# A change to a kernel

A Trainium2 kernel in Tile for eight cores. Each change is traced through the code before it is run; then its result is given, and at the end why.

## The inputs

From the reference program:

~~~python
kernel_name = 'mk_xattn_ffn_d1_seqx_r8_e438d3'
~~~

The reference program's inputs, by name, type and shape, before any split over the cores:

~~~text
x: bfloat16 [64, 64, 128]
ctx_1024: bfloat16 [64, 64, 128]
mask_BxS2_ff1: bfloat16 [64, 64]
L0_xattn_Wq: bfloat16 [128, 128]
L0_xattn_bq: bfloat16 [128]
L0_xattn_Wk: bfloat16 [128, 128]
L0_xattn_bk: bfloat16 [128]
L0_xattn_Wv: bfloat16 [128, 128]
L0_xattn_bv: bfloat16 [128]
L0_xattn_Wo: bfloat16 [128, 128]
L0_xattn_bo: bfloat16 [128]
L0_ffn_gate_w: bfloat16 [128, 8]
L0_ffn_c_fc: bfloat16 [8, 128, 512]
L0_ffn_fc_bias: bfloat16 [8, 1, 512]
L0_ffn_c_proj: bfloat16 [8, 512, 128]
L0_ffn_proj_bias: bfloat16 [8, 1, 128]
~~~

## The kernel

This version passes the check below. Lines that stand in the diff are not repeated here, as marked.

~~~python
import ml_dtypes
import numpy as np
import concourse.bass as bass
from concourse import mybir
BF = mybir.dt.bfloat16
F32 = mybir.dt.float32
U32 = mybir.dt.uint32
AF = mybir.ActivationFunctionType
AL = mybir.AluOpType
AX = mybir.AxisListType
GROUPS = [list(range(8))]
CAP = 1280.0
BIG = 1.0e30
def input_shard_spec():
    ranks = ("core_a", "core_b", "hbm")
    return {
        "x": (ranks, None, None),
        "ctx_1024": (ranks, None, None),
        "mask_BxS2_ff1": (ranks, None),
    }
def _consts():
# ... lines 22 to 32 stand in the diff
    V, S, T, P = nc.vector, nc.scalar, nc.tensor, nc.gpsimd
    x = ins["x"][:, :, :].flatten_outer_dims()
    ctx = ins["ctx_1024"][:, :, :].flatten_outer_dims()
    mask = ins["mask_BxS2_ff1"]
    out = outs[0][:, :, :].flatten_outer_dims()
    wq, wk, wv, wo = (ins["L0_xattn_W" + n] for n in "qkvo")
    bq, bk, bv, bo = (ins["L0_xattn_b" + n] for n in "qkvo")
    gw, cfc, fb = ins["L0_ffn_gate_w"], ins["L0_ffn_c_fc"], ins["L0_ffn_fc_bias"]
    cpj, pb = ins["L0_ffn_c_proj"], ins["L0_ffn_proj_bias"]
    table = nc.inline_tensor(_consts(), name="tbl")
# ... lines 43 to 66 stand in the diff
        w1 = B("w1", [128, 8, 512])
# ... lines 68 to 371 stand in the diff
        for h in range(2):
            nc.sync.dma_start(out=ov[:, h], in_=every[h][:])
~~~

## The check

Each version is built for the chip and then run in the instruction-level simulator with its race detector on. The run must end, and the outputs must be finite and agree with the reference within bounds. A version can fail by a data race, a semaphore race, a deadlock, NaN or inf, wrong values, a read of memory that it has not written, or a refusal by the build. The simulator fills memory that was never written with NaN and refuses most reads of bytes that still belong to an earlier tile. Tile gives a tile its slot at its first write; tiles of one tag take their slots in the order in which the code first writes them, while other ready work may be reordered; a deadlock over slots is found when the kernel is built.

## Change 1, to the kernel above

~~~diff
--- before.py
+++ after.py
@@ -22,11 +22,14 @@
     p = np.arange(128)
     eye = np.eye(128)
     upper = (p[:, None] < p[None, :]).astype(np.float32)
+    negi = -((p[:, None] % 64) == np.arange(64)[None, :]).astype(np.float32)
+    c = np.arange(64)
+    blk = (((c[None, :] % 32) // 16 == c[None, :] // 32) & ((c[None, :] % 16) // 8 == p[:, None] // 64)).astype(np.float32)
     head = ((p[:, None] % 32) // 8 == np.arange(4)[None, :]).astype(np.float32)
     iota = np.tile(np.arange(8)[None, :], (128, 1))
     ind = ((p[:, None] % 32) == np.arange(8)[None, :]).astype(np.float32)
     tri = (p[:, None] < np.arange(8)[None, :]).astype(np.float32)
-    table = np.concatenate([eye, -eye, upper, head, iota, ind, tri], axis=1)
+    table = np.concatenate([eye, head, iota, ind, tri, negi, blk, upper], axis=1)
     return np.ascontiguousarray(table).astype(ml_dtypes.bfloat16)
 def kernel(tc, ins, outs):
     nc = tc.nc
@@ -43,24 +46,20 @@
     with (
         tc.sbuf_pool(name="sb", bufs=1) as sb,
         tc.psum_pool(name="psw", bufs=2) as psw,
-        tc.psum_pool(name="psy", bufs=2) as psy,
-        tc.psum_pool(name="psm", bufs=2) as psm,
+        tc.psum_pool(name="psn", bufs=4) as psn,
+        tc.manual_schedule(),
     ):
-        def W(name, dt=F32, shape=(128, 2, 512)):
-            return psw.tile(list(shape), dt, name=name, tag="w")
-        def Y(name, shape=(128, 512), dt=F32):
-            return psy.tile(list(shape), dt, name=name, tag="y")
-        def M(name, shape=(128, 512), dt=F32):
-            return psm.tile(list(shape), dt, name=name, tag="m")
+        def W(name, shape=(128, 2, 512)):
+            return psw.tile(list(shape), F32, name=name, tag="w")
+        def N(name, shape=(128, 512), dt=F32):
+            return psn.tile(list(shape), dt, name=name, tag="n")
         def B(name, shape, dt=BF):
             return sb.tile(list(shape), dt, name=name)
-        S.preload_act_table_set("natural_log_exp_and_others")
         ctxn = B("ctx_nat", [128, 4, 128])
         xs = B("xs", [128, 4, 128])
         K = B("consts", [128, 412])
         wks, wqs, wvs, wos = (B("w" + n, [128, 128]) for n in "kqvo")
-        bcol = B("bcol", [128, 4])
-        bob = B("bo_bc", [128, 128])
+        brow = B("brow", [1, 4, 128])
         msk = B("msk", [8, 64])
         gws, gwb = B("gw", [128, 8]), B("gwb", [128, 8])
         pbs = B("pb", [8, 128])
@@ -68,304 +67,383 @@
         w1b = B("w1b", [128, 8, 512])
         w1c = B("w1c", [128, 8, 512])
         w2 = B("w2", [128, 8, 4, 128])
+        warm = B("warm", [128, 512])
+        V.memset(warm[:], 0.0)
         nc.sync.dma_start(out=ctxn[:], in_=ctx.rearrange("(t p) d -> p t d", p=128))
         S.dma_start(out=K[:], in_=table[:, :])
         nc.sync.dma_start(out=xs[:].rearrange("p (h s) d -> p h (s d)", h=2),
                           in_=x.rearrange("(h p s) d -> p h (s d)", h=2, s=2))
         S.dma_start(out=wks[:], in_=wk[:, :])
         nc.sync.dma_start(out=wqs[:], in_=wq[:, :])
-        S.dma_start(out=wvs[:], in_=wv[:, :])
-        def col(ap):
-            return ap[:].unsqueeze(1)
-        P.dma_start(out=bcol[:, 0:1], in_=col(bk))
-        P.dma_start(out=bcol[:, 1:2], in_=col(bq))
+        S.preload_act_table_set("natural_log_exp_and_others")
+        P.dma_start(out=brow[:, 0], in_=bk[:].unsqueeze(0))
+        P.dma_start(out=brow[:, 1], in_=bq[:].unsqueeze(0))
         P.dma_start(out=msk[:], in_=mask[:, :])
-        P.dma_start(out=bob[:], in_=bo[:].unsqueeze(0).to_broadcast([128, 128]))
-        P.dma_start(out=bcol[:, 2:3], in_=col(bv))
-        nc.sync.dma_start(out=wos[:], in_=wo[:, :])
+        nc.sync.dma_start(out=wvs[:], in_=wv[:, :])
+        P.dma_start(out=brow[:, 2], in_=bv[:].unsqueeze(0))
         nc.sync.dma_start(out=w1[:, 0:4], in_=cfc[0:4, :, :].rearrange("e d h -> d e h"))
         nc.sync.dma_start(out=w1b[:, 0:4], in_=cfc[0:4, 127, :].unsqueeze(0).to_broadcast([128, 4, 512]))
+        nc.sync.dma_start(out=wos[:], in_=wo[:, :])
         nc.sync.dma_start(out=w1[:, 4:8], in_=cfc[4:8, :, :].rearrange("e d h -> d e h"))
         nc.sync.dma_start(out=w1b[:, 4:8], in_=cfc[4:8, 127, :].unsqueeze(0).to_broadcast([128, 4, 512]))
         nc.sync.dma_start(out=w1c[127:128], in_=fb[:, :, :].rearrange("e o h -> o e h"))
-        P.dma_start(out=gws[:], in_=gw[:, :])
-        P.dma_start(out=gwb[:], in_=gw[127, :].unsqueeze(0).to_broadcast([128, 8]))
-        P.dma_start(out=pbs[:], in_=pb[:, 0, :])
-        for q in range(4):
-            nc.sync.dma_start(out=w2[:, 2 * q:2 * q + 2].rearrange("p e c d -> p (e c) d"),
-                              in_=cpj[2 * q:2 * q + 2, :, :].rearrange("e (c p) d -> p (e c) d", p=128))
-        ident, negi, upper = K[:, 0:128], K[:, 128:256], K[:, 256:384]
-        hm, iota8, ind8, tri8 = K[:, 384:388], K[:, 388:396], K[:, 396:404], K[:, 404:412]
+        ident, hm, iota8 = K[:, 0:128], K[:, 128:132], K[:, 132:140]
+        ind8, tri8, negi = K[:, 140:148], K[:, 148:156], K[:, 156:220]
+        blk, upper = K[:, 220:284], K[:, 284:412]
         ones = B("ones", [128, 128])
         onesf = B("onesf", [8, 128], F32)
         epst = B("eps", [128, 1], F32)
         mhalf = B("mhalf", [128, 2], F32)
-        vb = B("vb", [128, 8, 8, 18])
+        vb = B("vb", [128, 8, 4, 2, 32])
+        indE = B("indE", [128, 8, 64])
         xt = B("xt", [128, 4, 128])
+        hmf = B("hmf", [128, 4], F32)
+        selc = B("selc", [8, 1], F32)
         V.memset(epst[:], 1e-5)
         V.memset(ones[:], 1.0)
+        P.memset(vb[:], 0.0)
+        P.tensor_copy(indE[:], ind8.unsqueeze(2).to_broadcast([128, 8, 64]))
+        P.dma_start(out=brow[:, 3], in_=bo[:].unsqueeze(0))
+        P.dma_start(out=gws[:], in_=gw[:, :])
+        P.dma_start(out=gwb[:], in_=gw[127, :].unsqueeze(0).to_broadcast([128, 8]))
+        P.dma_start(out=pbs[:], in_=pb[:, 0, :])
+        P.memset(xt[:, :, 127:128], 1.0)
         P.memset(onesf[:], 1.0)
         P.memset(mhalf[:], -0.5)
-        P.memset(vb[:], 0.0)
-        P.memset(vb[0:64, :, :, 8:9], 1.0)
-        P.memset(vb[64:128, :, :, 17:18], 1.0)
-        P.memset(xt[:, :, 127:128], 1.0)
-        xb = B("xb", [128, 4, 128], F32)
-        hmf = B("hmf", [128, 4], F32)
-        bqs = B("bqs", [128, 1], F32)
-        bkf = B("bkf", [128, 1], F32)
-        bvf = B("bvf", [128, 1], F32)
-        selc = B("selc", [8, 1], F32)
+        for q in range(4):
+            nc.sync.dma_start(out=w2[:, 2 * q:2 * q + 2].rearrange("p e c d -> p (e c) d"),
+                              in_=cpj[2 * q:2 * q + 2, :, :].rearrange("e (c p) d -> p (e c) d", p=128))
         pid = V.partition_id()
-        V.tensor_copy(hmf[:], hm)
-        ctxT = B("ctxT", [128, 512])
-        tp = M("ctxT_ps", dt=BF)
-        for t in range(4):
-            T.transpose(tp[:, t * 128:(t + 1) * 128], ctxn[:, t], ident)
-        S.activation(ctxT[:], tp[:], AF.Copy)
-        kp = M("k_ps")
-        T.matmul(kp[:], wks[:], ctxT[:], start=True, stop=True)
-        kT = B("kT", [128, 512])
-        V.tensor_copy(bkf[:], bcol[:, 0:1])
-        S.activation(kT[:], kp[:], AF.Identity, bias=bkf[:, 0:1])
-        Kx = B("Kx", [128, 8, 4, 64])
-        for j in range(4):
-            V.tensor_scalar(Kx[:, :, j], kT[:].rearrange("p (b k) -> p b k", b=8), hmf[:, j:j + 1], None, op0=AL.mult)
+        wp = N("warm_ps")
+        def keep_warm(n):
+            for _ in range(n):
+                T.matmul(wp[:], warm[:, 0:128], warm[:], start=True, stop=True)
+        keep_warm(8)
         st = B("st", [128, 4, 6], F32)
         mv = B("mv", [128, 4, 2], F32)
         rs = B("rs", [128, 4], F32)
+        lnv = B("lnv", [128, 4], F32)
+        xh = B("xh", [128, 4, 128])
+        ctxT = [B(f"ctxT{h}", [128, 256]) for h in range(2)]
+        kT = [B(f"kT{h}", [128, 256]) for h in range(2)]
+        Kx = [B(f"Kx{h}", [128, 4, 4, 64]) for h in range(2)]
+        xT = [B(f"xT{h}", [128, 256]) for h in range(2)]
+        qT = [B(f"qT{h}", [128, 4, 64]) for h in range(2)]
+        V.tensor_copy(hmf[:], hm)
+        V.tensor_copy(selc[:], tri8[0:8, bass.ds(pid, 1)])
+        for h in range(2):
+            tp = N(f"ctxT_ps{h}", (128, 256), BF)
+            for t in range(2):
+                T.transpose(tp[:, t * 128:(t + 1) * 128], ctxn[:, 2 * h + t], ident)
+            S.activation(ctxT[h][:], tp[:], AF.Copy)
         for t in range(4):
             V.bn_stats(st[:, t], xs[:, t])
         for t in range(4):
             V.bn_aggr(mv[:, t], st[:, t])
-        lnv = B("lnv", [128, 4], F32)
         S.activation(lnv[:], mv[:, :, 1], AF.Ln, bias=epst[:, 0:1])
         S.activation(rs[:], lnv[:], AF.Exp, scale=-0.5)
-        xh = B("xh", [128, 4, 128])
         for t in range(4):
             V.tensor_scalar(xh[:, t], xs[:, t], mv[:, t, 0:1], rs[:, t:t + 1], op0=AL.subtract, op1=AL.mult)
-        xT = B("xT", [128, 512])
-        tp2 = M("xT_ps", dt=BF)
-        for t in range(4):
-            T.transpose(tp2[:].rearrange("p (h b s i) -> p h b s i", h=2, b=4, s=2)[:, t // 2, :, t % 2], xh[:, t], ident)
-        S.activation(xT[:], tp2[:], AF.Copy)
-        qp = M("q_ps")
-        T.matmul(qp[:], wqs[:], xT[:], start=True, stop=True)
-        qT = B("qT", [128, 8, 64])
-        V.tensor_copy(bqs[:], bcol[:, 1:2])
-        V.tensor_scalar(qT[:].rearrange("p a b -> p (a b)"), qp[:], bqs[:, 0:1], 8.0 ** -0.5, op0=AL.add, op1=AL.mult)
-        vp = W("v_ps", shape=(128, 8, 128))
-        for b in range(8):
-            for r in range(2):
-                T.matmul(vp[64 * r:64 * r + 64, b], ctxT[:, b * 64:(b + 1) * 64], wvs[:], start=True, stop=True, tile_position=(0, 64 * r))
-        vpv = vp[:].rearrange("p b (r h d) -> p b r h d", h=2, d=8)
-        S.activation(vb[0:64, :, :, 0:8], vpv[0:64, :, :, 0], AF.Copy)
-        V.tensor_copy(vb[64:128, :, :, 9:17], vpv[64:128, :, :, 1])
+        def kproj(h):
+            kp = N(f"k_ps{h}", (128, 256))
+            T.matmul(kp[:], wks[:], ctxT[h][:], start=True, stop=False)
+            T.matmul(kp[:], brow[:, 0], warm1[:, 0:256], start=False, stop=True)
+            S.activation(kT[h][:], kp[:], AF.Copy)
+        def kx(h):
+            src = kT[h][:].rearrange("p (b k) -> p b k", b=4)
+            for j in range(4):
+                if j < 2:
+                    V.tensor_scalar(Kx[h][:, :, j], src, hmf[:, j:j + 1], None, op0=AL.mult)
+                else:
+                    S.activation(Kx[h][:, :, j], src, AF.Copy, scale=hmf[:, j:j + 1])
+        def qproj(h):
+            tq = N(f"xT_ps{h}", (128, 256), BF)
+            for t in range(2):
+                T.transpose(tq[:].rearrange("p (b s i) -> p b s i", b=4, s=2)[:, :, t], xh[:, 2 * h + t], ident)
+            S.activation(xT[h][:], tq[:], AF.Copy)
+            qp = N(f"q_ps{h}", (128, 256))
+            T.matmul(qp[:], wqs[:], xT[h][:], start=True, stop=False)
+            T.matmul(qp[:], brow[:, 1], warm1[:, 0:256], start=False, stop=True)
+            V.tensor_scalar(qT[h][:].rearrange("p a b -> p (a b)"), qp[:], 8.0 ** -0.5, None, op0=AL.mult)
+        warm1 = B("onesrow", [1, 512])
+        V.memset(warm1[:], 1.0)
+        kproj(0)
+        kx(0)
+        qproj(0)
         bias = B("bias", [128, 2, 64])
-        mp = M("m_ps", shape=(128, 64))
+        mp = N("m_ps", (128, 64))
         for g in range(4):
             T.matmul(mp[32 * g:32 * g + 32], ident[0:8, 0:32], msk[:], start=True, stop=True, tile_position=(0, 32 * g))
         V.tensor_scalar(bias[:], mp[:].unsqueeze(1).to_broadcast([128, 2, 64]), 1.0, BIG, op0=AL.subtract, op1=AL.mult)
-        indE = B("indE", [128, 8, 64])
-        P.tensor_copy(indE[:], ind8.unsqueeze(2).to_broadcast([128, 8, 64]))
-        selT = B("selT", [16, 16, 64])
-        P.tensor_copy(selT[:], negi[0:16, 0:16].unsqueeze(2).to_broadcast([16, 16, 64]))
-        P.tensor_tensor(xb[:], xs[:], bob[:].unsqueeze(1).to_broadcast([128, 4, 128]), op=AL.add)
-        mx = B("mx", [128, 2, 4, 2, 4])
-        E = [[B(f"E{h}{gp}", [128, 2, 2, 4, 64]) for gp in range(2)] for h in range(2)]
-        def qcols(rows, h, b4):
-            return qT[rows, 4 * h + b4]
-        def scores(h, gp):
-            sT = W(f"sT{h}{gp}", shape=(128, 2, 2, 4, 64))
+        mx = [[B(f"mx{h}{g}", [128, 2, 4]) for g in range(4)] for h in range(2)]
+        E = [[B(f"E{h}{g}", [128, 2, 4, 64]) for g in range(4)] for h in range(2)]
+        sTt = {}
+        def nat(h, gp):
+            gs = (2 * gp, 2 * gp + 1)
+            nt = {g: N(f"nat{h}{g}", (128, 2, 4, 64)) for g in gs}
+            for bp in range(2):
+                c = 4 * h + 2 * bp
+                for g in gs:
+                    r8 = slice(32 * g, 32 * g + 8)
+                    T.matmul(nt[g][:, bp], indE[r8, c:c + 2].rearrange("p a b -> p (a b)"),
+                             bias[r8, 0].unsqueeze(1).to_broadcast([8, 4, 64]), start=bp == 0, stop=False, skip_group_check=True, tile_position=(32 * g, 0))
+            for b4 in range(4):
+                hf = slice(64 * (b4 % 2), 64 * (b4 % 2) + 64)
+                for g in gs:
+                    r = slice(32 * g, 32 * g + 32)
+                    T.matmul(nt[g][hf, b4 // 2], qT[h][r, b4], Kx[h][r, b4], start=False, stop=b4 == 3, skip_group_check=True,
+                             tile_position=(32 * g, 64 * (b4 % 2)))
+            for g in gs:
+                V.reduce_max(mx[h][g][:].rearrange("p a b -> p (a b)"), nt[g][:].rearrange("p a b c -> p (a b) c"), axis=AX.X)
+        def skq(h, gp):
+            sT = sTt[h, gp] = W(f"sT{h}{gp}", (128, 2, 2, 4, 64))
+            gs = (2 * gp, 2 * gp + 1)
+            for gi, g in enumerate(gs):
+                r8 = slice(32 * g, 32 * g + 8)
+                T.matmul(sT[:, gi], bias[r8].rearrange("p a b -> p (a b)"),
+                         ind8[r8, 4 * h:4 * h + 4].unsqueeze(1).unsqueeze(3).to_broadcast([8, 2, 4, 64]),
+                         start=True, stop=False, skip_group_check=True, tile_position=(32 * g, 0))
+            for jj in range(2):
+                for b4 in range(4):
+                    for gi, g in enumerate(gs):
+                        r = slice(32 * g, 32 * g + 32)
+                        T.matmul(sT[:, gi, jj, b4], Kx[h][r, b4, 2 * jj:2 * jj + 2].rearrange("p a b -> p (a b)"), qT[h][r, b4],
+                                 start=False, stop=False, skip_group_check=True, tile_position=(32 * g, 0))
+        def negm(h, gp):
+            sT = sTt[h, gp]
             for gi in range(2):
                 g = 2 * gp + gi
-                r = slice(32 * g, 32 * g + 32)
-                r8 = slice(32 * g, 32 * g + 8)
-                nat = Y(f"nat{h}{g}", shape=(128, 2, 4, 64))
                 for bp in range(2):
-                    c = 4 * h + 2 * bp
-                    T.matmul(nat[:, bp], indE[r8, c:c + 2].rearrange("p a b -> p (a b)"),
-                             bias[r8, 0].unsqueeze(1).to_broadcast([8, 4, 64]), start=bp == 0, stop=False, skip_group_check=True, tile_position=(32 * g, 0))
-                for b4 in range(4):
-                    b = 4 * h + b4
-                    T.matmul(nat[64 * (b4 % 2):64 * (b4 % 2) + 64, b4 // 2], qcols(r, h, b4),
-                             Kx[r, b], start=False, stop=b4 == 3, skip_group_check=True,
-                             tile_position=(32 * g, 64 * (b4 % 2)))
-                V.reduce_max(mx[:, h, g].rearrange("p a b -> p (a b)"), nat[:].rearrange("p a b c -> p (a b) c"), axis=AX.X)
+                    for jj in range(2):
+                        for b2 in range(2):
+                            for h2 in range(2):
+                                rr = slice(64 * b2, 64 * b2 + 64)
+                                T.matmul(sT[64 * h2:64 * h2 + 64, gi, jj, 2 * bp + b2],
+                                         mx[h][g][rr, bp, 2 * jj + h2:2 * jj + h2 + 1].to_broadcast([64, 64]), negi[rr],
+                                         start=False, stop=bp == 1 and jj == 1, skip_group_check=True, tile_position=(64 * b2, 64 * h2))
+                S.activation(E[h][g][:].rearrange("p b c d -> p (b c d)"), sT[:, gi].rearrange("p b c d -> p (b c d)"), AF.Exp)
+        cd = {}
+        def ctxd(h, gp):
+            if gp == 0:
+                cd[h] = N(f"cd{h}", (128, 2, 4, 64))
+            o = cd[h]
+            for g in (2 * gp, 2 * gp + 1):
+                rows = slice(32 * g, 32 * g + 32)
+                for jj in range(2):
+                    T.matmul(o[rows, 0], blk[:, 32 * jj:32 * jj + 32], E[h][g][:, jj], start=jj == 0, stop=False,
+                             skip_group_check=True, tile_position=(0, 32 * g))
                 for jj in range(2):
                     for b4 in range(4):
-                        b = 4 * h + b4
-                        T.matmul(sT[:, gi, jj, b4], Kx[r, b, 2 * jj:2 * jj + 2].rearrange("p a b -> p (a b)"), qcols(r, h, b4),
-                                 start=jj == 0 and b4 == 0, stop=False, skip_group_check=True, tile_position=(32 * g, 0))
-                for jj in range(2):
-                    T.matmul(sT[:, gi, jj], bias_lhs(r8), ind_rhs(r8, h),
-                             start=False, stop=False, skip_group_check=True, tile_position=(32 * g, 0))
-            mtp = M(f"mt_ps{h}{gp}", shape=(16, 128), dt=BF)
-            T.transpose(mtp[:], mx[:, h, 2 * gp:2 * gp + 2].rearrange("p a b c -> p (a b c)"), ident)
-            mT = B(f"mT{h}{gp}", [16, 128])
-            S.activation(mT[:], mtp[:], AF.Copy)
-            for gi in range(2):
-                for bp in range(2):
-                    for jj in range(2):
-                        c = 8 * gi + 4 * bp + 2 * jj
-                        T.matmul(sT[:, gi, jj, 2 * bp:2 * bp + 2], selT[:, c:c + 2].rearrange("p a b -> p (a b)"),
-                                 mT[:], start=False, stop=bp == 1 and jj == 1, skip_group_check=True)
-            S.activation(E[h][gp][:].rearrange("p a b c d -> p (a b c d)"), sT[:].rearrange("p a b c d -> p (a b c d)"), AF.Exp)
-        def bias_lhs(r8):
-            return bias[r8].rearrange("p a b -> p (a b)")
-        def ind_rhs(r8, h):
-            return ind8[r8, 4 * h:4 * h + 4].unsqueeze(2).to_broadcast([8, 4, 64])
+                        T.matmul(o[rows, 1, b4], vb[:, 4 * h + b4, g, jj], E[h][g][:, jj, b4], start=False, stop=jj == 1 and b4 == 3,
+                                 skip_group_check=True, tile_position=(0, 32 * g))
+        def lnd(h):
+            lnD = B(f"lnD{h}", [128, 256], F32)
+            rD = B(f"rD{h}", [128, 256], F32)
+            S.activation(lnD[:], cd[h][:, 0].rearrange("p a b -> p (a b)"), AF.Ln)
+            S.activation(rD[:], lnD[:], AF.Exp, scale=-1.0)
+            return rD
+        nat(0, 0)
+        skq(0, 0)
+        kproj(1)
+        kx(1)
+        qproj(1)
+        nat(0, 1)
+        vp = W("v_ps", (128, 8, 128))
+        for q in range(2):
+            T.matmul(vp[:, 4 * q:4 * q + 4], warm1[:, 0:128], brow[:, 2].unsqueeze(1).to_broadcast([1, 4, 128]),
+                     start=True, stop=False, skip_group_check=True)
+        for b in range(8):
+            for r in range(2):
+                T.matmul(vp[64 * r:64 * r + 64, b], ctxT[b // 4][:, (b % 4) * 64:(b % 4) * 64 + 64], wvs[:], start=False, stop=b % 4 == 3,
+                         skip_group_check=True, tile_position=(0, 64 * r))
+        vpv = vp[:].rearrange("p b (c j r d) -> p b c j r d", c=4, j=2, r=2)
+        for r in range(2):
+            rows = slice(64 * r, 64 * r + 64)
+            for j in range(2):
+                dst = vb[rows, :, :, j, 16 * j + 8 * r:16 * j + 8 * r + 8]
+                S.activation(dst, vpv[rows, :, :, j, r], AF.Copy)
+        negm(0, 0)
+        skq(0, 1)
+        nat(1, 0)
+        negm(0, 1)
+        ctxd(0, 0)
+        skq(1, 0)
+        ctxd(0, 1)
+        nat(1, 1)
+        rD0 = lnd(0)
+        negm(1, 0)
+        skq(1, 1)
         x2 = B("x2", [128, 4, 128], F32)
         xtT = [B(f"xtT{h}", [128, 2, 128]) for h in range(2)]
-        mx8 = B("mx8", [128, 4, 8], F32)
-        ix8 = B("ix8", [128, 4, 8], U32)
-        lg = B("lg", [128, 4, 8], F32)
         gwh, gwl = B("gwh", [128, 8]), B("gwl", [128, 8])
         gwf = B("gwf", [128, 8], F32)
-        sel = B("sel", [128, 4, 2, 8])
-        idf = B("idf", [128, 4, 2], F32)
-        pr = B("pr", [128, 4, 2], F32)
-        dl = B("dl", [128, 4], F32)
         P.tensor_tensor(gwf[:], gws[:], gwb[:], op=AL.subtract)
         P.tensor_copy(gwh[:], gwf[:])
         P.tensor_tensor(gwl[:], gwf[:], gwh[:], op=AL.subtract)
         for e in range(8):
             P.tensor_tensor(w1c[0:127, e], w1[0:127, e], w1b[0:127, e], op=AL.subtract)
-        def after(h):
-            cp = M(f"ctx_ps{h}", shape=(128, 2, 16, 9))
-            cpf = cp[:].rearrange("p t h d -> p t (h d)")
-            for b4 in range(4):
-                b = 4 * h + b4
-                for pr8 in range(8):
-                    g, jj = pr8 // 2, pr8 % 2
-                    T.matmul(cpf[64 * (b4 % 2):64 * (b4 % 2) + 64, b4 // 2, 18 * pr8:18 * pr8 + 18],
-                             E[h][g // 2][:, g % 2, jj, b4], vb[:, b, pr8], start=True, stop=True,
-                             tile_position=(0, 64 * (b4 % 2)))
-            rd = B(f"rd{h}", [128, 2, 16], F32)
-            cn = B(f"cn{h}", [128, 2, 16, 8])
-            V.reciprocal(rd[:], cp[:, :, :, 8])
-            V.tensor_tensor(cn[:], cp[:, :, :, 0:8], rd[:].unsqueeze(3).to_broadcast([128, 2, 16, 8]), op=AL.mult)
-            t1 = M(f"cT_ps{h}", shape=(128, 256), dt=BF)
-            for t in range(2):
-                T.transpose(t1[:, t * 128:(t + 1) * 128], cn[:, t].rearrange("p a b -> p (a b)"), ident)
+        mv2 = [B(f"mv2{h}", [128, 2, 2], F32) for h in range(2)]
+        rs2 = [B(f"rs2{h}", [128, 2], F32) for h in range(2)]
+        def after_a(h, rD):
             cT = B(f"cT{h}", [128, 2, 128])
-            S.activation(cT[:].rearrange("p s (b i) -> p b s i", b=4), t1[:].rearrange("p (b s i) -> p b s i", b=4, s=2), AF.Identity, bias=bvf[:, 0:1])
-            ao = M(f"ao_ps{h}", shape=(128, 2, 128))
-            for par in range(2):
-                T.matmul(ao[:, par], cT[:, par], wos[:], start=True, stop=True)
-            xh2 = x2[:, 2 * h:2 * h + 2]
-            V.tensor_tensor(xh2, ao[:], xb[:, 2 * h:2 * h + 2], op=AL.add)
+            V.tensor_tensor(cT[:].rearrange("p s (b i) -> p b s i", b=4), cd[h][:, 1].rearrange("p b (s i) -> p b s i", s=2),
+                            rD[:].rearrange("p (b s i) -> p b s i", b=4, s=2), op=AL.mult)
+            ao = N(f"ao_ps{h}", (128, 2, 128))
+            T.matmul(ao[:], warm1[:, 0:128], brow[:, 3].unsqueeze(1).to_broadcast([1, 2, 128]), start=True, stop=False, skip_group_check=True)
+            for par in range(2):
+                T.matmul(ao[:, par], cT[:, par], wos[:], start=False, stop=par == 1, skip_group_check=True)
+            V.tensor_tensor(x2[:, 2 * h:2 * h + 2], ao[:], xs[:, 2 * h:2 * h + 2], op=AL.add)
             st2 = B(f"st2{h}", [128, 2, 6], F32)
-            mv2 = B(f"mv2{h}", [128, 2, 2], F32)
-            ve = B(f"ve{h}", [128, 2], F32)
-            rs2 = B(f"rs2{h}", [128, 2], F32)
             for par in range(2):
                 V.bn_stats(st2[:, par], x2[:, 2 * h + par])
             for par in range(2):
-                V.bn_aggr(mv2[:, par], st2[:, par])
-            V.tensor_scalar(ve[:], mv2[:, :, 1], 1e-5, None, op0=AL.add)
-            P.tensor_tensor(rs2[:], ve[:], mhalf[:], op=AL.pow)
-            for par in range(2):
-                V.tensor_scalar(xt[:, 2 * h + par, 0:127], x2[:, 2 * h + par, 0:127], mv2[:, par, 0:1], rs2[:, par:par + 1],
+                V.bn_aggr(mv2[h][:, par], st2[:, par])
+            if h == 0:
+                ln2 = B("ln2", [128, 2], F32)
+                S.activation(ln2[:], mv2[h][:, :, 1], AF.Ln, bias=epst[:, 0:1])
+                S.activation(rs2[h][:], ln2[:], AF.Exp, scale=-0.5)
+            else:
+                ve = B("ve", [128, 2], F32)
+                V.tensor_scalar(ve[:], mv2[h][:, :, 1], 1e-5, None, op0=AL.add)
+                P.tensor_tensor(rs2[h][:], ve[:], mhalf[:], op=AL.pow)
+        def after_b(h):
+            for par in range(2):
+                V.tensor_scalar(xt[:, 2 * h + par, 0:127], x2[:, 2 * h + par, 0:127], mv2[h][:, par, 0:1], rs2[h][:, par:par + 1],
                                 op0=AL.subtract, op1=AL.mult)
-            t2 = M(f"xtT_ps{h}", shape=(128, 256), dt=BF)
+            t2 = N(f"xtT_ps{h}", (128, 256), BF)
             for par in range(2):
                 T.transpose(t2[:, par * 128:(par + 1) * 128], xt[:, 2 * h + par], ident)
-            S.activation(xtT[h][:].rearrange("p a b -> p (a b)"), t2[:], AF.Copy)
-            lp = M(f"lg_ps{h}", shape=(128, 2, 8))
+            V.tensor_copy(xtT[h][:].rearrange("p a b -> p (a b)"), t2[:])
+        mx8 = B("mx8", [128, 4, 8], F32)
+        ix8 = B("ix8", [128, 4, 8], U32)
+        lg = [B(f"lg{h}", [128, 2, 8], F32) for h in range(2)]
+        sel = [B(f"sel{h}", [128, 2, 2, 8]) for h in range(2)]
+        idf = B("idf", [128, 4, 2], F32)
+        pr = B("pr", [128, 4, 2], F32)
+        dl = B("dl", [128, 4], F32)
+        def router_mm(h):
+            lp = N(f"lg_ps{h}", (128, 2, 8))
             for par in range(2):
                 T.matmul(lp[:, par], xtT[h][:, par], gwh[:], start=True, stop=False)
                 T.matmul(lp[:, par], xtT[h][:, par], gwl[:], start=False, stop=True)
+            V.tensor_copy(lg[h][:], lp[:])
+        def router(h):
             hs = slice(2 * h, 2 * h + 2)
-            V.tensor_copy(lg[:, hs], lp[:])
-            for par in range(2):
-                V.max(mx8[:, 2 * h + par], lg[:, 2 * h + par])
-            for par in range(2):
-                V.max_index(ix8[:, 2 * h + par], mx8[:, 2 * h + par], lg[:, 2 * h + par])
+            for par in range(2):
+                V.max(mx8[:, 2 * h + par], lg[h][:, par])
+            for par in range(2):
+                V.max_index(ix8[:, 2 * h + par], mx8[:, 2 * h + par], lg[h][:, par])
             V.tensor_copy(idf[:, hs], ix8[:, hs, 0:2])
-            V.tensor_tensor(sel[:, hs], iota8.unsqueeze(1).unsqueeze(1).to_broadcast([128, 2, 2, 8]),
+            V.tensor_tensor(sel[h][:], iota8.unsqueeze(1).unsqueeze(1).to_broadcast([128, 2, 2, 8]),
                             idf[:, hs].unsqueeze(3).to_broadcast([128, 2, 2, 8]), op=AL.is_equal)
             V.tensor_tensor(dl[:, hs], mx8[:, hs, 0], mx8[:, hs, 1], op=AL.subtract)
-        V.tensor_copy(bvf[:], bcol[:, 2:3])
         cnts = B("cnts", [1, 16], F32)
         allc = B("allc", [8, 16], F32)
         pieces = [B(f"piece{h}", [128, 2, 128]) for h in range(2)]
         every = [B(f"every{h}", [128, 8, 256]) for h in range(2)]
-        V.tensor_copy(selc[:], tri8[0:8, bass.ds(pid, 1)])
+        hh = [[B(f"h{h}{e}", [128, 4, 256]) for e in range(8)] for h in range(2)]
+        def fc1(u):
+            h, e = u // 8, u % 8
+            hp = W(f"hp{h}{e}", (128, 4, 256))
+            for c in range(4):
+                T.matmul(hp[:, c], w1c[:, e, c * 128:(c + 1) * 128], xtT[h][:].rearrange("p a b -> p (a b)"), start=True, stop=True)
+            S.activation(hh[h][e][:].rearrange("p a b -> p (a b)"), hp[:].rearrange("p a b -> p (a b)"), AF.Gelu)
+        def fc2(u):
+            h, e = u // 8, u % 8
+            yp = N(f"y{h}{e}", (128, 2, 128))
+            for par in range(2):
+                for c in range(4):
+                    T.matmul(yp[:, par], hh[h][e][:, c, par * 128:(par + 1) * 128], w2[:, e, c], start=c == 0, stop=c == 3)
+            return yp
+        acc = [B(f"acc{h}", [128, 2, 128], F32) for h in range(2)]
+        cw = B("cw", [128, 4, 8], F32)
+        ysb = {}
+        def park(u):
+            yp = fc2(u)
+            ysb[u] = B(f"ysb{u}", [128, 2, 128])
+            V.tensor_copy(ysb[u][:], yp[:])
+        def comb(u, src, last):
+            h, e = u // 8, u % 8
+            for par in range(2):
+                t = 2 * h + par
+                dst = pieces[h][:, par] if last else acc[h][:, par]
+                V.scalar_tensor_tensor(dst, src[:, par], cw[:, t, e:e + 1], acc[h][:, par], op0=AL.mult, op1=AL.add)
         with tc.collective(replica_groups=GROUPS, shared_outs=[allc[:], every[0][:], every[1][:]], sems=3) as cc:
             sem_c, sem_0, sem_1 = cc.sems
-            for gp in range(2):
-                scores(0, gp)
-            for gp in range(2):
-                scores(1, gp)
-            after(0)
-            after(1)
-            cps = M("cnt_ps", shape=(1, 16))
+            after_a(0, rD0)
+            negm(1, 1)
+            ctxd(1, 0)
+            ctxd(1, 1)
+            rD1 = lnd(1)
+            S.preload_act_table_set("gelu_and_others")
+            after_b(0)
+            after_a(1, rD1)
+            router_mm(0)
+            router(0)
+            fc1(0)
+            fc1(1)
+            after_b(1)
+            router_mm(1)
+            router(1)
+            cps = N("cnt_ps", (1, 16))
             for t in range(4):
-                T.matmul(cps[:], ones[:, 0:1], sel[:, t].rearrange("p a b -> p (a b)"), start=t == 0, stop=t == 3)
+                T.matmul(cps[:], ones[:, 0:1], sel[t // 2][:, t % 2].rearrange("p a b -> p (a b)"), start=t == 0, stop=t == 3)
             V.tensor_copy(cnts[:], cps[:])
             inc = cc.remote_dma_broadcast_einops(allc[:], cnts[:], remote_sem=sem_c, repeat="R p f -> S (R p) f")
+            NP = 7
             th = B("th", [128, 4], F32)
-            S.activation(th[:], dl[:], AF.Tanh, scale=0.5)
-            V.tensor_scalar(pr[:, :, 0], th[:], 0.5, 0.5, op0=AL.mult, op1=AL.add)
-            V.tensor_scalar(pr[:, :, 1], th[:], -0.5, 0.5, op0=AL.mult, op1=AL.add)
-            hh = [[B(f"h{h}{e}", [128, 4, 256]) for e in range(8)] for h in range(2)]
-            def fc1(h, e):
-                hp = W(f"hp{h}{e}", shape=(128, 4, 256))
-                for c in range(4):
-                    T.matmul(hp[:, c], w1c[:, e, c * 128:(c + 1) * 128], xtT[h][:].rearrange("p a b -> p (a b)"), start=True, stop=True)
-                S.activation(hh[h][e][:].rearrange("p a b -> p (a b)"), hp[:].rearrange("p a b -> p (a b)"), AF.Gelu)
-            for e in range(4):
-                fc1(0, e)
+            for u in range(NP):
+                fc1(u + 2)
+                if u == 2:
+                    S.activation(th[:], dl[:], AF.Tanh, scale=0.5)
+                park(u)
+                if u == 2:
+                    V.tensor_scalar(pr[:, :, 0], th[:], 0.5, 0.5, op0=AL.mult, op1=AL.add)
+                    V.tensor_scalar(pr[:, :, 1], th[:], -0.5, 0.5, op0=AL.mult, op1=AL.add)
             cc.wait_inc(sem_c, inc, acquire=[allc[:]])
-            rp = M("rank_ps", shape=(128, 4, 16))
+            rp = N("rank_ps", (128, 4, 16))
             T.matmul(rp[:], selc[:].to_broadcast([8, 128]), allc[:].unsqueeze(1).to_broadcast([8, 4, 16]), start=True, stop=False, skip_group_check=True)
             T.matmul(rp[:, :, 8:16], onesf[:], allc[:, 0:8].unsqueeze(1).to_broadcast([8, 4, 8]), start=False, stop=False, skip_group_check=True)
-            sf = sel[:].rearrange("p t k e -> p t (k e)")
+            sf = [s[:].rearrange("p t k e -> p t (k e)") for s in sel]
             for h in range(2):
                 for t in range(2 * h + 2):
-                    T.matmul(rp[:, 2 * h:2 * h + 2], upper if t >= 2 * h else ones[:], sf[:, t].unsqueeze(1).to_broadcast([128, 2, 16]),
+                    T.matmul(rp[:, 2 * h:2 * h + 2], upper if t >= 2 * h else ones[:], sf[t // 2][:, t % 2].unsqueeze(1).to_broadcast([128, 2, 16]),
                              start=False, stop=False, skip_group_check=True)
-                T.matmul(rp[:, 2 * h + 1], ident, sf[:, 2 * h], start=False, stop=h == 1, skip_group_check=True)
+                T.matmul(rp[:, 2 * h + 1], ident, sf[h][:, 0], start=False, stop=h == 1, skip_group_check=True)
             km = B("km", [128, 4, 16], F32)
-            cw = B("cw", [128, 4, 8], F32)
             cwb = B("cwb", [128, 4, 8])
-            V.scalar_tensor_tensor(km[:], rp[:], CAP, sel[:].rearrange("p t k e -> p t (k e)"), op0=AL.is_lt, op1=AL.mult)
+            for h in range(2):
+                V.scalar_tensor_tensor(km[:, 2 * h:2 * h + 2], rp[:, 2 * h:2 * h + 2], CAP, sf[h], op0=AL.is_lt, op1=AL.mult)
             kmv = km[:].rearrange("p t (k e) -> p t k e", k=2)
             V.tensor_tensor(kmv, kmv, pr[:].unsqueeze(3).to_broadcast([128, 4, 2, 8]), op=AL.mult)
             V.tensor_tensor(cw[:], kmv[:, :, 0], kmv[:, :, 1], op=AL.add)
             V.tensor_copy(cwb[:], cw[:])
-            cwt = M("cwt_ps", shape=(8, 4, 128), dt=BF)
+            cwt = N("cwt_ps", (8, 4, 128), BF)
             for t in range(4):
                 T.transpose(cwt[:, t], cwb[:, t], ident)
             cwT = B("cwT", [8, 4, 128])
             V.tensor_copy(cwT[:], cwt[:])
-            bp_ = M("base_ps", shape=(128, 4, 128))
+            bp_ = N("base_ps", (128, 4, 128))
             for t in range(4):
                 T.matmul(bp_[:, t], cwT[:, t], pbs[:], start=True, stop=True)
-            acc = B("acc", [128, 4, 128], F32)
-            V.tensor_tensor(acc[:], bp_[:], x2[:], op=AL.add)
-            def fc2(h, e, yp):
-                for par in range(2):
-                    for c in range(4):
-                        T.matmul(yp[:, e % 2, par], hh[h][e][:, c, par * 128:(par + 1) * 128], w2[:, e, c], start=c == 0, stop=c == 3)
-                for par in range(2):
-                    t = 2 * h + par
-                    dst = pieces[h][:, par] if e == 7 else acc[:, t]
-                    V.scalar_tensor_tensor(dst, yp[:, e % 2, par], cw[:, t, e:e + 1], acc[:, t], op0=AL.mult, op1=AL.add)
-            order = [(h, e) for h in range(2) for e in range(8)]
-            yp = None
-            for i, (h, e) in enumerate(order):
-                if i + 4 < 16:
-                    fc1(*order[i + 4])
-                if e % 2 == 0:
-                    yp = Y(f"y{h}{e}", shape=(128, 2, 2, 128))
-                fc2(h, e, yp)
-                if e == 7:
-                    inc = cc.remote_dma_broadcast_einops(every[h][:], pieces[h][:].rearrange("p a b -> p (a b)"),
-                                                         remote_sem=(sem_0, sem_1)[h], repeat="R p f -> S p R f")
-                    if h == 0:
-                        inc0 = inc
+            for h in range(2):
+                V.tensor_tensor(acc[h][:], bp_[:, 2 * h:2 * h + 2], x2[:, 2 * h:2 * h + 2], op=AL.add)
+            def send(h):
+                return cc.remote_dma_broadcast_einops(every[h][:], pieces[h][:].rearrange("p a b -> p (a b)"),
+                                                      remote_sem=(sem_0, sem_1)[h], repeat="R p f -> S p R f")
+            todo = list(range(NP))
+            for u in range(NP, 16):
+                if u + 2 < 16:
+                    fc1(u + 2)
+                yp = fc2(u)
+                comb(u, yp, u == 15)
+                for _ in range(2):
+                    if todo:
+                        comb(todo[0], ysb[todo[0]], len(todo) == 1)
+                        todo.pop(0)
+                        if not todo:
+                            inc0 = send(0)
+            inc = send(1)
             cc.wait_inc(sem_0, inc0, acquire=[every[0][:]])
             cc.wait_inc(sem_1, inc, acquire=[every[1][:]])
         ov = out.rearrange("(r h p s) d -> p h r (s d)", r=8, p=128, h=2)
~~~

### Trace

1. Diff by hunk.
 - `_consts`: columns reordered to eye, head, iota, ind, tri, negi, blk, upper.
 - Pools: `psw` 2 slots of 2 banks, `psn` 4 slots of 1 bank, `tc.manual_schedule()`.
 - Loads: `brow` [1,4,128] replaces `bcol`/`bob`; `warm` is added; DMAs are reordered.
 - Projections: split into halves `ctxT[h]`, `kT[h]`, `Kx[h]`, `xT[h]`, `qT[h]`; biases become K=1 matmuls.
 - Scores: split into `nat`, `skq`, `negm`; the transpose of `mx` and `selT` are gone.
 - Context: `ctxd` gives transposed context and denominators in one bank, `cd[h]`; `lnd` inverts the denominators.
 - FFN: `park`, `comb`, `NP = 7`; `send(h)` on `sem_0`, `sem_1`.

2. Constants. Widths 128+4+8+8+8 = 156, +64 = 220, +64 = 284, +128 = 412, which equals `K`. Slices 0:128, 128:132, 132:140, 140:148, 148:156, 156:220, 220:284 and 284:412 match the order. In `negi` the minus acts on the float array, since `.astype` binds first.

3. PSUM space. W is 2*512*4 = 4096 B, two banks, times 2 slots = 4. N is 2048 B, one bank, times 4 = 4. The total is 8 of 8. Every N shape is at most 512 fp32 (`nat` 2*4*64 = 512, `rank_ps` 64, `base_ps` 512), and `cwt_ps` is 512 bf16.

4. Can the four N slots deadlock with code order kept? First writes: warm, ctxT0, ctxT1, k0, xT0, q0, m, nat00, nat01, k1, xT1, q1, nat02, nat03, nat10, nat11, cd0, nat12, nat13, ao0, cd1, xtT0, ao1, lg0, xtT1, lg1, cnt, y00 to y06, rank, cwt, base, then the other y tiles.
 - `cd0` is last read by the `cT` multiply, which precedes `ao_ps0` in code. Only nat12 and nat13 are first written inside its life.
 - `cd1` lives past xtT0 only, and its last read precedes ao1.
 - `warm_ps` has no access after `keep_warm(8)`.
 Each new tile therefore waits only on instructions written earlier.

5. W slots: sT00, v, sT01, sT10, sT11, hp00 and so on. sT01 takes v's slot after the four `vb` copies, which precede `skq(0,1)`. sT10 takes sT00's slot after `negm(0,0)` and its `AF.Exp`. sT11 follows sT01's Exp in `negm(0,1)`. hp00 comes after `negm(1,0)`. No cycle.

6. Names and first reads. `kproj` reads `warm1`, created and memset before `kproj(0)`. `brow[:, 0..3]` are each loaded by a Pool DMA earlier in code. `vb` is zeroed by Pool before the ScalarE copies. `xt[:, :, 127:128]` gets 1.0 and `after_b` writes 0:127. `selc` and `hmf` read `K` after its DMA. `cw` is complete before the first `comb`.

7. K=1 biases: `brow[:, 0]` is [1,128] and `warm1[:, 0:256]` is [1,256], giving [128,256] as `kp`. For V, the start matmul covers 512 columns of each bank, then the 64-column tiles accumulate with `start=False`. Adding bv before the softmax average is equal, since the weights sum to one.

8. Does `skq` clear anything it needs? Its first matmul per bank is the bias with `start=True` over all 128 partitions and 512 columns; every later one has `start=False`. The right operand `ind8[r8, 4h:4h+4]` becomes [8,2,4,64], matching (jj, b4, q). A masked key gets -1e30, and its Exp is 0.

9. `negm` indices. For g=0, bp=0, jj=0, b2=0, h2=0: the stationary is `mx[0:64, 0, 0:1]` broadcast to 64 columns, the moving operand `negi[0:64]`, the output `sT[0:64, gi, 0, 0]`. The sum gives -mx[q] in column q. For the last trip, b2=1, h2=1, bp=1, jj=1: rows 64:128, head 3, batch 3. `nat` put batch 2bp+b2 at partitions 64*b2, so the heads and batches agree.

10. `negm` row tiles. The trips b2=0 and b2=1 use `tile_position` rows 0 and 64, and both write partitions 64*h2 of the same bank, at columns 2bp and 2bp+1. Is that a bank conflict? The Trainium skill's PSUM page says two TensorE writes from different row tiles of one tiling mode into one bank and quadrant raise a collision on silicon, and that software must keep them apart; 64 columns is beyond the size where the error appeared. No wait stands between these trips, so on silicon the hazard is real. The bytes written are disjoint, and the sums do not depend on the order. The TensorE page has matmuls start and end in program order. Whether the simulator's detector models concurrent row tiles is not shown by any printed line. The question stays open as the main risk.

11. `ctxd` flags. For group g the first `blk` matmul has `start=True` and clears only quadrant g of the bank, so other groups' sums stand. `o[rows, 1, b4]` at jj=0 finds clear bits and overwrites; jj=1 adds. `vb[.., g, jj]` places head 4g+2jj+r at columns 16jj+8r, and `blk` column cc of block jj is one exactly where cc//16 == jj and (cc%16)//8 == p//64. Numerator and denominator rows agree. All tiles here use row 0.

12. `after_a`: `cd[h][:, 1]` is the only PSUM input of the `cT` multiply and `rD` is SBUF. The view (b, s i) to (s, b i) matches the token order of `tq`, whose 32-element bf16 runs are even and aligned for the paired transpose write. The output bias adds bo over [128,2,128] first, then two accumulating matmuls.

13. FFN trips. fc1(0) and fc1(1) come early; the park loop makes units 2 to 8, and unit 8 reads `xtT[1]`, written in `after_b(1)` before the loop. The later loop makes 9 to 15. At u=7: comb 7, 0, 1. At u=8: 8, 2, 3. At u=9: 9, 4, 5. At u=10: 10, then 6 as last into `pieces[0]`, then `send(0)`. Half 0 gets 0 to 7 once each; half 1 ends at u=15 into `pieces[1]`, then `send(1)`.

14. Semaphores. `sem_c` is waited with its own `inc` before that name is reassigned; `inc0` and the final `inc` go to `sem_0` and `sem_1`. Each has one broadcast and one wait, as its acquire list requires. `dl` is complete from `router(1)` before Tanh; `pr` is written before `cw`.

15. Weighing. Slots, flags, index maps, first writes and semaphores all close. The riskiest new access is `tile_position=(64 * b2, 64 * h2)` in `negm`, two row tiles in one bank; disjoint columns `2 * bp + b2` and in-order matmuls keep the values right, though not the silicon rule. The forecast is that the version passes, with a bank conflict reported as B as the leading alternative.

Verdict before the run: it passes the check (chance of passing: 62 in 100).

### Result

The version failed with a data race.

~~~text
concourse.bass_interp.WorkerRaceCondition: Worker process crashed during simulation: 1 (exit code 1), 2 (exit code 1), 3 (exit code 1), 4 (exit code 1), 5 (exit code 1), 6 (exit code 1), 7 (exit code 1), 8 (exit code 1)
Worker 1 raised bass_rust.PsumBankConflict: PSUM bank conflict (core 0): PE WRITE(sT00_271) and the earlier PE WRITE(sT00_271) both use PSUM bank 0, partitions 0-31, and nothing orders them: the earlier instruction is PE instruction #178 and engine PE is only synchronized with PE instructions through #112. PSUM collision: two Tensor Engine matmuls from different row tiles (stationary operands at SBUF partitions 0 and 64, tiling mode 64x64) write the same PSUM bank quadrant (partitions 0-63 and 0-63) without ordering. The PE array runs different row tiles of one tiling mode concurrently; on trn [cut]
Prior Instruction I-345 :  PE Matmult out=[dt.float32@sT00_271_set:[[1024, 64], [1, 64]]] in=[dt.bfloat16@consts_107_set+156:[[412, 64], [1, 64]], dt.bfloat16@mx00_239_set:[[8, 64], [0, 64]]] start_tensor_calc=False stop_tensor_calc=False tile_size=(64, 64) tile_position=(0, 0) ldweights=False  layer=timed_kernel
Current Instruction I-347 :  PE Matmult out=[dt.float32@sT00_271_set+64:[[1024, 64], [1, 64]]] in=[dt.bfloat16@consts_107_set+26524:[[412, 64], [1, 64]], dt.bfloat16@mx00_239_set+512:[[8, 64], [0, 64]]] start_tensor_calc=False stop_tensor_calc=False tile_size=(64, 64) tile_position=(64, 0) ldweights=False  layer=timed_kernel
Prior Instruction Traceback:
File "kernel.py", line 265, in kernel
negm(0, 0)
File "kernel.py", line 221, in negm
T.matmul(sT[64 * h2:64 * h2 + 64, gi, jj, 2 * bp + b2],
~~~

## Trying a fix

Step 10: `PE WRITE(sT00_271)` from row 0, instruction #178, races the next `b2` trip's write from row 64. A repair must leave one row tile per bank. One 128-row matmul against a full negative identity covers both trips; no other printed bank group mixes row tiles.

~~~diff
--- before.py
+++ after.py
@@ -23,5 +23,5 @@
     eye = np.eye(128)
     upper = (p[:, None] < p[None, :]).astype(np.float32)
-    negi = -((p[:, None] % 64) == np.arange(64)[None, :]).astype(np.float32)
+    negi = -eye
     c = np.arange(64)
     blk = (((c[None, :] % 32) // 16 == c[None, :] // 32) & ((c[None, :] % 16) // 8 == p[:, None] // 64)).astype(np.float32)
@@ -58,5 +58,5 @@
         ctxn = B("ctx_nat", [128, 4, 128])
         xs = B("xs", [128, 4, 128])
-        K = B("consts", [128, 412])
+        K = B("consts", [128, 476])
         wks, wqs, wvs, wos = (B("w" + n, [128, 128]) for n in "kqvo")
         brow = B("brow", [1, 4, 128])
@@ -89,6 +89,6 @@
         nc.sync.dma_start(out=w1c[127:128], in_=fb[:, :, :].rearrange("e o h -> o e h"))
         ident, hm, iota8 = K[:, 0:128], K[:, 128:132], K[:, 132:140]
-        ind8, tri8, negi = K[:, 140:148], K[:, 148:156], K[:, 156:220]
-        blk, upper = K[:, 220:284], K[:, 284:412]
+        ind8, tri8, negi = K[:, 140:148], K[:, 148:156], K[:, 156:284]
+        blk, upper = K[:, 284:348], K[:, 348:476]
         ones = B("ones", [128, 128])
         onesf = B("onesf", [8, 128], F32)
@@ -216,10 +216,8 @@
                 for bp in range(2):
                     for jj in range(2):
-                        for b2 in range(2):
-                            for h2 in range(2):
-                                rr = slice(64 * b2, 64 * b2 + 64)
-                                T.matmul(sT[64 * h2:64 * h2 + 64, gi, jj, 2 * bp + b2],
-                                         mx[h][g][rr, bp, 2 * jj + h2:2 * jj + h2 + 1].to_broadcast([64, 64]), negi[rr],
-                                         start=False, stop=bp == 1 and jj == 1, skip_group_check=True, tile_position=(64 * b2, 64 * h2))
+                        for h2 in range(2):
+                            T.matmul(sT[64 * h2:64 * h2 + 64, gi, jj, 2 * bp:2 * bp + 2],
+                                     mx[h][g][:, bp, 2 * jj + h2:2 * jj + h2 + 1].to_broadcast([128, 64]), negi,
+                                     start=False, stop=bp == 1 and jj == 1, skip_group_check=True, tile_position=(0, 64 * h2))
                 S.activation(E[h][g][:].rearrange("p b c d -> p (b c d)"), sT[:, gi].rearrange("p b c d -> p (b c d)"), AF.Exp)
         cd = {}
~~~

Each `negm` matmul now contracts all 128 partitions at row 0, and column 64*b2+q receives -mx of partition 64*b2+q, as before. `K` grows to 156+128+64+128 = 476 columns, 128 bytes more per partition. `skq` still writes the bank from row 32*g, but in a 32-row mode, which the message's clause about one tiling mode leaves out. The remaining risk is a later fault in the long new FFN and softmax paths that this one hid. Chance of passing: 77 in 100.

The patched version passed the check.

The pass confirms that the conflict is gone and that no second fault that the check reports hid behind it; the patched version was not run on a chip. The patch cures the fault and adds no wait, giving up only the 64-row packing inside `negm`. "A repair must leave one row tile per bank" is false: a wait between the row tiles would also do, and for g = 1 `skq` still enters from row 32.

## Why change 1 failed

The deciding rule is in the message and in the Trainium skill's PSUM page: two row tiles of one tiling mode may not write one bank and quadrant without ordering, disjoint columns or not. On a chip these writes can collide. Before the change, `selT[:, c:c + 2]` and `mT` contracted the same 16 rows for both batches, so the matmuls that subtracted the maximum never differed in row tile.

The trace in hindsight. Step 10 found the place, `tile_position=(64 * b2, 64 * h2)`, stated the rule and called the silicon hazard real, then left open whether the detector models concurrent row tiles. The check runs with a race detector on and fails a version by a data race, so a hazard that the step itself called real and without a wait should have decided the forecast.

The step leaned on matmuls that start and end in program order. The Trainium skill's TensorE page also has packed tiles start about 4 ns apart and overlap, and it puts row tiles in separate PSUM banks. Program order therefore does not keep the writes apart. `2 * bp + b2` changes only columns, and with h2 fixed both trips share the partitions `64 * h2:64 * h2 + 64`; that was visible before the run.

Step 15 repeated the error by saying that disjoint columns and in-order matmuls keep the values right; the PSUM page's measurements for row tiles in one bank and quadrant, error 1004 at four or more columns per matmul and silently wrong sums at 1-2, count against that. The index map of step 9 and the column counts of step 2 hold, and the patched version builds on both.

To carry over. When a change splits a contraction over `tile_position` rows, list the PSUM bank and 32-partition quadrant each row tile writes; two row tiles of one tiling mode on the same bank and quadrant conflict even at disjoint columns unless a wait or an explicit drain orders them, and TensorE queue order does not separate them.
